# A change to a kernel

A Trainium2 kernel in raw Bass. Each change is traced through the code before it is run; then its result is given, and at the end why.

## The inputs

From the reference program:

~~~python
kernel_name = 'mk_xattn_seq_d2_seqx_r8_ae75f2'
~~~

The reference program's inputs, by name, type and shape:

~~~text
x: float32 [4, 256, 256]
ctx_2048: float32 [4, 256, 256]
mask_1x1xSxS2_fc1: float32 [1, 1, 256, 256]
mask_Bx1xSxS2_ff1: float32 [4, 1, 256, 256]
L0_xattn_ln1_s: float32 [256]
L0_xattn_ln1_b: float32 [256]
L0_xattn_w_qkv: float32 [256, 768]
L0_xattn_b_qkv: float32 [768]
L0_xattn_w_ao: float32 [256, 256]
L0_xattn_b_ao: float32 [256]
L0_xattn_ln2_s: float32 [256]
L0_xattn_ln2_b: float32 [256]
L0_xattn_w_q: float32 [256, 256]
L0_xattn_b_q: float32 [256]
L0_xattn_w_kv: float32 [256, 512]
L0_xattn_b_kv: float32 [512]
L0_xattn_w_co: float32 [256, 256]
L0_xattn_b_co: float32 [256]
L0_xattn_ln3_s: float32 [256]
L0_xattn_ln3_b: float32 [256]
L0_xattn_w1: float32 [256, 1024]
L0_xattn_b1: float32 [1024]
L0_xattn_w2: float32 [1024, 256]
L0_xattn_b2: float32 [256]
L1_xattn_ln1_scale: float32 [256]
L1_xattn_ln1_offset: float32 [256]
L1_xattn_wq1: float32 [256, 2048]
L1_xattn_bq1: float32 [2048]
L1_xattn_wk1: float32 [256, 2048]
L1_xattn_bk1: float32 [2048]
L1_xattn_wv1: float32 [256, 2048]
L1_xattn_bv1: float32 [2048]
L1_xattn_wo1: float32 [2048, 256]
L1_xattn_bo1: float32 [256]
L1_xattn_bias_k1: float32 [1, 1, 16, 128]
L1_xattn_bias_v1: float32 [1, 1, 16, 128]
L1_xattn_ln2_scale: float32 [256]
L1_xattn_ln2_offset: float32 [256]
L1_xattn_wq2: float32 [256, 2048]
L1_xattn_bq2: float32 [2048]
L1_xattn_wk2: float32 [256, 2048]
L1_xattn_bk2: float32 [2048]
L1_xattn_wv2: float32 [256, 2048]
L1_xattn_bv2: float32 [2048]
L1_xattn_wo2: float32 [2048, 256]
L1_xattn_bo2: float32 [256]
L1_xattn_bias_k2: float32 [1, 1, 16, 128]
L1_xattn_bias_v2: float32 [1, 1, 16, 128]
L1_xattn_ln_mlp_scale: float32 [256]
L1_xattn_ln_mlp_offset: float32 [256]
L1_xattn_w_fc1: float32 [256, 1024]
L1_xattn_b_fc1: float32 [1024]
L1_xattn_w_fc2: float32 [1024, 256]
L1_xattn_b_fc2: float32 [256]
~~~

## The kernel

This version passes the check below. Parts that the changes do not touch are left out, as marked.

~~~python
from contextlib import ExitStack
import concourse.bass as bass
import concourse.mybir as mybir
P = 128
B, S, D = 4, 256, 256
TOK = B * S
NT = TOK // P
KD = D // P
QT = S // P
H0, HD0 = 16, 16
H1, HD1 = 16, 128
FF = 1024
# ... lines 13 to 19 left out
HG = P // HD0
TURN_LAG, PV_LAG = 3, 4
# ... lines 22 to 24 left out
for _name, _n in (("ln1_s", 2), ("ln1_b", 2), ("bq_s", 2), ("bk_s", 2), ("bv_s", 2), ("ln2_s", 2), ("ln2_b", 2),
                  ("bq_c", 2), ("bk_c", 2), ("bv_c", 2), ("ln3_s", 2), ("ln3_b", 2), ("b1", 8),
# ... lines 27 to 32 left out
def build(nc, x_in, enc_in, mask_self, mask_cross, consts, vec_in, row_in, w_qkv_in, w_ao_in, w_q_in, w_kv_in,
# ... lines 34 to 39 left out
    with ExitStack() as ctx:
        def sb(name, shape, dt=f32):
            return in_turn.enter_context(nc.sbuf_tensor(name, shape, dt))
        def sem(name):
            return ctx.enter_context(nc.semaphore(name))
        in_turn = ctx
        x_acc = sb("x_acc", [P, NT, D])
        encT = sb("encT", [P, KD, TOK], f32)
        encTh = sb("encTh", [P, KD, TOK], f32r)
        encTl = sb("encTl", [P, KD, TOK], f32r)
        const = sb("const", [P, P + HG])
        ident = const[:, 0:P]
        head_rows = [const[:, P + j:P + j + 1] for j in range(HG)]
        vec = sb("vec", [P, NVEC])
# ... lines 54 to 59 stand in the diff
        rstd = sb("rstd", [P, NT])
        xn = sb("xn", [P, NT, D])
        w_up = sb("w_up", [P, KD, FF])
        w_down = sb("w_down", [P, NF, D])
        hT = sb("hT", [P, KD, TOK])
        raw_qk = [sb(f"raw_qk{i}", [P, 2, KD, HD1]) for i in range(2)]
        raw_v = sb("raw_v", [P, KD, 2 * HD1])
        raw_o = sb("raw_o", [P, 2, D])
        raw_vb = sb("raw_vb", [P, 2, 2 * HD1])
        bkh = sb("bkh", [P, PH * H1], f32r)
# ... lines 70 to 72 left out
        in_turn.close()
        in_turn = ctx
        ch = sb("ch", [P, 2, TOK], f32r)
        cl = sb("cl", [P, 2, TOK], f32r)
        first = ExitStack()
        in_turn = first
        w_qkv = sb("w_qkv", [P, KD, 3 * D])
        w_ao = sb("w_ao", [P, KD, D])
        w_q = sb("w_q", [P, KD, D])
        w_kv = sb("w_kv", [P, KD, 2 * D])
# ... lines 83 to 92 stand in the diff
        umin = sb("umin", [P, 2, QT])
        p0 = [sb(f"p0_{i}", [P, QT, S]) for i in range(2)]
# ... lines 95 to 101 stand in the diff
        hTh = sb("hTh", [P, KD, TOK], f32r)
        hTl = sb("hTl", [P, KD, TOK], f32r)
        wqk_h = [sb(f"wqk_h{i}", [P, 2, KD, HD1], f32r) for i in range(2)]
        wqk_l = [sb(f"wqk_l{i}", [P, 2, KD, HD1], f32r) for i in range(2)]
        wv_h = sb("wv_h", [P, KD, 2 * HD1], f32r)
        wv_l = sb("wv_l", [P, KD, 2 * HD1], f32r)
        wo_h = sb("wo_h", [P, 2, D], f32r)
        wo_l = sb("wo_l", [P, 2, D], f32r)
        v_bias = sb("v_bias", [P, 2 * HD1])
        qh = sb("qh", [P, 2, TOK], f32r)
# ... lines 112 to 125 left out
        bank = [ctx.enter_context(nc.psum_tensor(f"bank{i}", [P, CH], f32)) for i in range(8)]
        d_x, d_enc, d_const, d_vec, d_row = sem("d_x"), sem("d_enc"), sem("d_const"), sem("d_vec"), sem("d_row")
        d_m, d_w0, d_up = sem("d_m"), sem("d_w0"), sem("d_up")
        d_up2 = sem("d_up2")
        d_qk = [sem("d_qk0"), sem("d_qk1")]
        d_v, d_o, d_vb, d_out = sem("d_v"), sem("d_o"), sem("d_vb"), sem("d_out")
        init = sem("init")
        enc_mm, enc_ev = sem("enc_mm"), sem("enc_ev")
        enc_hi, enc_lo = sem("enc_hi"), sem("enc_lo")
        ln_st, ln_mv, ln_eps, ln_rstd, ln_xn = (sem(n) for n in ("ln_st", "ln_mv", "ln_eps", "ln_rstd", "ln_xn"))
        ln_mm, ln_ev = sem("ln_mm"), sem("ln_ev")
        hsp = sem("hsp")
        a_encb, a_mask = sem("a_encb"), sem("a_mask")
# ... lines 139 to 144 stand in the diff
        g_mm, g_hi, g_lo = sem("g_mm"), sem("g_hi"), sem("g_lo")
        v_mm, v_t, v_hi, v_lo = sem("v_mm"), sem("v_t"), sem("v_hi"), sem("v_lo")
        s_mm, s_max, s_nm, s_exp, s_rs, s_pn = (sem(n) for n in ("s_mm", "s_max", "s_nm", "s_exp", "s_rs", "s_pn"))
        t_mm, t_hi, t_lo = sem("t_mm"), sem("t_hi"), sem("t_lo")
        pv_mm, c_hi, c_lo = sem("pv_mm"), sem("c_hi"), sem("c_lo")
        o_mm, o_x = sem("o_mm"), sem("o_x")
        PAST = 4
        def start_counts(eng, *signals):
            for signal in signals:
                eng.sem_inc(signal, PAST)
        def col(name, i=0):
            return vec[:, ds(VEC[name] + i, 1)]
# ... lines 157 to 162 left out
        def before(a, kind, b):
            return (0, B - 1) if isinstance(a, int) and a == B else (kind, b - 1)
# ... lines 165 to 186 left out
        def _(sp):
# ... lines 188 to 190 left out
            for wt, src in ((w_qkv, w_qkv_in), (w_ao, w_ao_in), (w_q, w_q_in), (w_kv, w_kv_in), (w_co, w_co_in)):
                sp.dma_start(wt[:, :, :], src.rearrange("(k p) n -> p k n", p=P)).then_inc(d_w0, 16)
# ... lines 193 to 195 left out
            def load_pair(n, first):
                for i in range(2):
# ... lines 198 to 201 left out
                    if i == 0:
# ... lines 203 to 208 left out
                        sp.dma_start(raw_vb[:, :, :], vb_in[ds(n, 1)].rearrange(
                            "a (c m) -> a c m", c=2).to_broadcast([P, 2, 2 * HD1])).then_inc(d_vb, 16)
# ... lines 211 to 230 left out
                sp.dma_start(out[2 * j * P:(2 * j + 2) * P, :].rearrange("(t p) d -> p t d", p=P),
                             x_acc[:, 2 * j:2 * j + 2, :]).then_inc(d_out, 16)
            sp.wait_ge(d_out, 16 * (NT // 2))
        @block.gpsimd
        def _(pool):
            count_reg = pool.alloc_register()
            other_reg = pool.alloc_register()
            start_counts(pool, v_lo)
            pool.dma_start(const[:, :], consts).then_inc(d_const, 16)
            pool.dma_start(vec[:, :], vec_in).then_inc(d_vec, 16)
# ... lines 241 to 247 stand in the diff
                               ALU.mult, ALU.mult).then_inc(init, 1)
            pool.wait_ge(init, 4)
            pool.tensor_tensor(bkl[:, :], vec[:, VEC["bias_k"]:VEC["bias_k"] + PH * H1], bkh[:, :],
                               ALU.subtract).then_inc(init, 1)
            def layer_norm(call):
                c, t0, n, _ = call
                count = held(pool, count_reg, t0 + n)
                pool.wait_ge(init, 3)
                pool.wait_ge(ln_mv, count)
                pool.tensor_scalar(var_eps[:, 0:n], mean_var[:, 0:n, 1], 1.0, EPS, ALU.mult,
                                   ALU.add).then_inc(ln_eps, 1)
# ... lines 259 to 262 left out
            def key_rows(g, h, unit):
                if h % HG == 0:
                    count = held(pool, count_reg, unit + 1)
                else:
                    count = None
                if isinstance(g, int) and g < 4:
                    used = None
                else:
                    used = held(pool, other_reg, g - 3)
                pool.wait_ge(init, 3)
                if count is not None:
# ... lines 274 to 281 stand in the diff
                pool.wait_ge(init, 3)
                pool.wait_ge(a_rs, count)
                if turned is not None:
                    pool.wait_ge(a_tmm, turned)
                for t in range(QT):
                    pool.tensor_scalar(pn0[h % 4][:, t, :], p0[h % 2][:, t, :], rsum0[:, h % 4, t:t + 1], 1.0,
                                       ALU.mult, ALU.mult).then_inc(a_pn, 1)
            def attention0(a, kind, b, first, next):
                g = a * H0
                if first:
# ... lines 292 to 294 left out
                for s in range(H0):
                    if s + 2 < H0:
                        key_rows(g + s + 2, s + 2, a * 2 + (s + 2) // HG)
                    elif next is not None:
                        key_rows(g + s + 2, s + 2 - H0, a * 2 + 2)
                    if s >= 1:
                        normalise(g + s - 1, s - 1)
                    elif not first:
                        normalise(g - 1, H0 - 1)
                    if s == 5 and next is not None:
                        layer_norm(ln_l0(a + 1, 0))
                        if next[0] == 1:
                            pool.wait_ge(a_vmm, a * 2 + 2)
                            pool.tensor_copy(encb[:, :, :], encT[:, :, ds(next[1] * S, S)]).then_inc(a_encb, 1)
                if next is None:
                    normalise(g + H0 - 1, H0 - 1)
            all_l0(attention0)(pool)
            pool.tensor_scalar(encTh[:, :, :], encT[:, :, :], 1.0, 1.0, ALU.mult, ALU.mult).then_inc(enc_hi, 1)
            pool.wait_ge(enc_hi, 1)
            pool.tensor_tensor(encTl[:, :, :], encT[:, :, :], encTh[:, :, :], ALU.subtract).then_inc(enc_lo, 1)
            layer_norm(LN_MLP0)
            def split_lo(lo, raw, hi, s):
                pool.tensor_tensor(lo, raw, hi, ALU.subtract).then_inc(s, 1)
# ... lines 318 to 330 left out
            def key_bias(n, c, scores_done):
                count = held(pool, count_reg, PAST + scores_done)
                pool.wait_ge(init, 3)
                pool.wait_ge(s_mm, count)
                for dst, src in ((kh, bkh), (kl, bkl)):
                    pool.tensor_copy(dst[:, :, 2 * c:2 * c + 2, S:SP], src[:, ds(n * 2, 2)].unsqueeze(
                        2).unsqueeze(3).to_broadcast([P, 2, 2, 2])).then_inc(kb, 1)
            def norm(g, s):
                count = held(pool, count_reg, g + 1)
                turned = held(pool, other_reg, PAST + g - 1)
                pool.wait_ge(init, 3)
                pool.wait_ge(t_mm, turned)
                pool.wait_ge(s_rs, count)
                for t in range(QT):
                    pool.tensor_scalar(pn[s % 2][:, t, :], pr[s % 4][:, t, 0:S], rs[:, s % 4, t:t + 1], 1.0,
                                       ALU.mult, ALU.mult).then_inc(s_pn, 1)
            def value_lo(n, j):
                pool.wait_ge(v_hi, n * 4 + j + 1)
                pool.tensor_tensor(vl[:, 2 * j:2 * j + 2, :], vt[j % 2][:, :, :], vh[:, 2 * j:2 * j + 2, :],
                                   ALU.subtract).then_inc(v_lo, 1)
# ... lines 351 to 386 left out
                layer_norm(ln_l1(ph))
                value_lo(n0, 0)
                value_lo(n0, 1)
                pair(n0, True, False)
                with pool.Fori(1, PAIRS - 1) as p:
                    pair(n0 + p, False, False)
                pair(n0 + (PAIRS - 1), False, True)
            layer_norm(LN_MLP1)
        @block.scalar
# ... lines 396 to 401 stand in the diff
                for j in range(n // 2):
                    count = held(act, count_reg, t0 // 2 + j + 1)
                    act.wait_ge(d_vec, 16)
                    act.wait_ge(ln_mm, count)
# ... lines 406 to 422 stand in the diff
                act.activation(ct0[:, m, :], bank[4 + m][:, 0:S], ACT.Identity,
                               bias=col(("bv_s", "bv_c")[kind], m), scale=1.0).then_inc(a_cev, 1)
            def attention0(a, kind, b, first, next):
                g = a * H0
                def normed(a, kind):
                    names = (("ln1_s", "ln1_b"), ("ln2_s", "ln2_b"))[kind]
                    ln_out(ln_l0(a, 0), hb, lambda k: col(names[0], k), lambda k: col(names[1], k))
                def pt(g, h):
# ... lines 431 to 450 stand in the diff
                        vals((a * 2 + 1, 1))
                        if not first:
# ... lines 453 to 458 stand in the diff
                        context((a * 2, 0), kind)
                        if next is not None:
                            vals((a * 2 + 2, 0))
                if next is None:
                    for s in range(TURN_LAG):
                        pt(g + H0 + s - TURN_LAG, H0 + s - TURN_LAG)
                    context((a * 2 + 1, 1), kind)
            for j in range(NT // 2):
                act.wait_ge(enc_mm, j + 1)
                for k in range(KD):
                    act.activation(encT[:, k, 2 * j * P:(2 * j + 2) * P], bank[j % 2][:, k * S:(k + 1) * S],
                                   ACT.Copy).then_inc(enc_ev, 1)
            all_l0(attention0)(act)
            def mlp(call, m, func, scale, offset, bias):
                ln_out(call, hT, scale, offset)
                for c in range(TOK // CH):
                    for f in range(NF):
                        act.wait_ge(m_up, (2 * m + c) * NF + f + 1)
                        act.activation(gelu[:, f, :], bank[f % 4][:, :], func, bias=bias(f),
                                       scale=1.0).then_inc(m_gelu, 1)
            mlp(LN_MLP0, 0, ACT.Gelu_apprx_tanh, lambda k: col("ln3_s", k), lambda k: col("ln3_b", k),
                lambda f: col("b1", f))
            def proj_hi(n, i, turn=None):
                grp, head = n * 8 + (i if turn is None else turn), n * 2 + group_head(i)
# ... lines 483 to 486 left out
                if group_is_key(i):
                    act.activation(kh[:, hh, 2 * c:2 * c + 2, 0:S], bank[6][:, :].rearrange(
                        "p (b s) -> p b s", b=2), ACT.Identity, bias=col("bk", head), scale=1.0).then_inc(g_hi, 1)
                else:
                    act.activation(qh[:, hh, c * CH:(c + 1) * CH], bank[6][:, :], ACT.Identity,
                                   bias=col("bq", head), scale=1.0).then_inc(g_hi, 1)
            def split_hi(hi, raw, loaded, count, s):
                act.wait_ge(loaded, count)
                act.activation(hi, raw, ACT.Copy).then_inc(s, 1)
# ... lines 496 to 504 left out
            def value_hi(n, j):
                act.wait_ge(v_t, PAST + n * 4 + j + 1)
                act.activation(vh[:, 2 * j:2 * j + 2, :], vt[j % 2][:, :, :], ACT.Copy).then_inc(v_hi, 1)
            def pt_hi(g, s):
                act.wait_ge(t_mm, PAST + g + 1)
                act.activation(pth[s % 2][:, :, :], bank[4][:, :], ACT.Copy).then_inc(t_hi, 1)
            def ctx_hi(g, s, n):
# ... lines 512 to 515 left out
                act.activation(ch[:, hh, b * S:(b + 1) * S], bank[5][:, 0:S], ACT.Identity,
                               bias=col("bias_v", n * 2 + hh), scale=1.0).then_inc(c_hi, 1)
            def exps(g, s):
                act.wait_ge(s_nm, g + 1)
                for t in range(QT):
                    act.activation(pr[s % 4][:, t, :], bank[2 * (s % 2) + t][:, 0:S + 1], ACT.Exp,
                                   bias=nm[:, s % 4, t:t + 1], scale=float(HD1) ** -0.5,
# ... lines 523 to 555 left out
            with act.Fori(0, PH) as ph:
# ... lines 557 to 565 left out
                ln_out(ln_l1(ph), hT, lambda k: col("lnx_s", ph * 2 + k), lambda k: col("lnx_b", ph * 2 + k))
                act.wait_ge(ln_ev, ln_l1(ph)[1] + NT)
                act.activation(hTh[:, :, :], hT[:, :, :], ACT.Copy).then_inc(hsp, 1)
# ... lines 569 to 582 left out
            mlp(LN_MLP1, 1, ACT.Gelu, lambda k: col("lnm_s", k), lambda k: col("lnm_b", k),
                lambda f: col("b_fc1", f))
        @block.vector
        def _(dve):
# ... lines 587 to 599 left out
            def ln_rows(call):
                c, t0, n, x0 = call
                dve.wait_ge(ln_rstd, c + 1)
                for t in range(n):
                    if t == 0 and not (isinstance(c, int) and c == 0):
                        dve.wait_ge(ln_mm, t0 // 2)
                    dve.tensor_scalar(xn[:, t, :], x_acc[:, ds(x0 + t, 1), :].rearrange("p a d -> p (a d)"),
                                      mean_var[:, t, 0:1], rstd[:, t:t + 1], ALU.subtract,
                                      ALU.mult).then_inc(ln_xn, 1)
            def layer_norm(call):
                ln_stats(call)
# ... lines 611 to 619 stand in the diff
                    used = held(dve, other_reg, a * (2 * H0))
                    dve.wait_ge(d_x, 16)
                    dve.wait_ge(a_u, used)
                    dve.wait_ge(d_m, loaded)
                else:
                    dve.wait_ge(d_m, 16)
                dve.tensor_copy(msk[:, :, :], msk_next[:, :, :]).then_inc(a_mask, 1)
                dve.tensor_scalar(pen[:, :, :], msk_next[:, :, :], -MASKED, MASKED, ALU.mult,
                                  ALU.add).then_inc(a_mask, 1)
                dve.wait_ge(a_mask, i * 2 + 2)
            def add_out0(a, b):
                dve.wait_ge(a_omm, a + 1)
                xs = x_acc[:, ds(b * QT, QT), :]
                dve.tensor_tensor(xs, xs, bank[7][:, :].rearrange("p (t d) -> p t d", t=QT), ALU.add).then_inc(a_x, 1)
            def row_sums(g, h):
                dve.wait_ge(a_p, g * 2 + 2)
                dve.reciprocal(rsum0[:, h % 4, :], psum0[:, h % 4, :]).then_inc(a_rs, 1)
            def attention0(a, kind, b, first, next):
# ... lines 638 to 648 stand in the diff
                    if s >= 1 or not first:
                        row_sums(g - 1, (s - 1) % H0)
                    count = held(dve, count_reg, g + 1)
                    used = None if isinstance(g, int) and g < 2 else held(dve, other_reg, g * 2 - 2)
                    dve.wait_ge(a_mask, 2)
                    if used is not None:
                        dve.wait_ge(a_p, used)
                    dve.wait_ge(a_t, count)
# ... lines 657 to 664 stand in the diff
                            dve.wait_ge(d_x, 16)
                            dve.wait_ge(a_x, count)
                        ln_stats(ln_l0(a + 1, next[1]))
                    if s == 6 and next is not None:
# ... lines 669 to 678 stand in the diff
            dve.wait_ge(d_vec, 16)
            dve.wait_ge(d_const, 16)
            dve.wait_ge(enc_mm, NT // 2)
            all_l0(attention0)(dve)
            def mlp(call, m):
                layer_norm(call)
                for c in range(TOK // CH):
                    for j in range(2):
                        g = 2 * (2 * m + c) + j
                        dve.wait_ge(m_down, g + 1)
                        xs = x_acc[:, 4 * c + 2 * j:4 * c + 2 * j + 2, :]
                        dve.tensor_tensor(xs, xs, bank[4 + j][:, :].rearrange("p (t d) -> p t d", t=2),
                                          ALU.add).then_inc(m_x, 1)
            mlp(LN_MLP0, 0)
            dve.wait_ge(m_x, NT // 2)
            def proj_lo(n, i, turn=None):
                head, hh, c = n * 2 + group_head(i), group_head(i), i // 4
                dve.wait_ge(g_hi, n * 8 + (i if turn is None else turn) + 1)
                if group_is_key(i):
                    dve.scalar_tensor_tensor(out=kl[:, hh, 2 * c:2 * c + 2, 0:S],
                                             in0=bank[6][:, :].rearrange("p (b s) -> p b s", b=2),
                                             scalar=col("bk", head), in1=kh[:, hh, 2 * c:2 * c + 2, 0:S],
                                             op0=ALU.add, op1=ALU.subtract).then_inc(g_lo, 1)
                else:
                    dve.scalar_tensor_tensor(out=ql[:, hh, c * CH:(c + 1) * CH], in0=bank[6][:, :],
                                             scalar=col("bq", head), in1=qh[:, hh, c * CH:(c + 1) * CH],
                                             op0=ALU.add, op1=ALU.subtract).then_inc(g_lo, 1)
            def pt_lo(g, s):
                dve.wait_ge(t_hi, g + 1)
                dve.tensor_tensor(ptl[s % 2][:, :, :].rearrange("p t k -> p (t k)"), bank[4][:, :],
                                  pth[s % 2][:, :, :].rearrange("p t k -> p (t k)"), ALU.subtract).then_inc(t_lo, 1)
            def ctx_lo(g, s, n):
                hh, b = s % 2, s // 2
                dve.wait_ge(c_hi, g + 1)
                dve.scalar_tensor_tensor(out=cl[:, hh, b * S:(b + 1) * S], in0=bank[5][:, 0:S],
                                         scalar=col("bias_v", n * 2 + hh), in1=ch[:, hh, b * S:(b + 1) * S],
                                         op0=ALU.add, op1=ALU.subtract).then_inc(c_lo, 1)
            def row_max(g, s):
# ... lines 717 to 721 left out
                dve.tensor_scalar(nm[:, s % 4, :], mx[:, s % 4, :], -float(HD1) ** -0.5, None,
                                  ALU.mult).then_inc(s_nm, 1)
# ... lines 724 to 726 left out
            def values(n, j):
# ... lines 728 to 730 left out
                dve.tensor_tensor(vt[j % 2][:, :, :], bank[7][:, :].rearrange("p (t m) -> p t m", t=2),
                                  v_bias[:, :].unsqueeze(1).to_broadcast([P, 2, 2 * HD1]), ALU.add).then_inc(v_t, 1)
            def add_out(n, j):
                dve.wait_ge(o_mm, PAST + n * 4 + j + 1)
                xs = x_acc[:, 2 * j:2 * j + 2, :]
                dve.tensor_tensor(xs, xs, bank[7][:, :].rearrange("p (t d) -> p t d", t=2),
                                  ALU.add).then_inc(o_x, 1)
# ... lines 738 to 763 left out
            with dve.Fori(0, PH) as ph:
# ... lines 765 to 772 left out
                dve.tensor_tensor(hTl[:, :, :], hT[:, :, :], hTh[:, :, :], ALU.subtract).then_inc(hsp, 1)
# ... lines 774 to 787 left out
                ctx_lo(g + 7, 7, n)
                for j in range(1, B):
                    add_out(n, j)
                dve.wait_ge(o_x, PAST + (n0 + PAIRS) * 4)
            mlp(LN_MLP1, 1)
        @block.tensor
        def _(pe):
            count_reg = pe.alloc_register()
            other_reg = pe.alloc_register()
# ... lines 797 to 802 stand in the diff
                        last = pe.transpose(bank[bk][:, k * S + t * P:k * S + (t + 1) * P],
                                            src[:, 2 * j + t, k * P:(k + 1) * P], ident)
                last.then_inc(signal, 1)
            for j in range(NT // 2):
                if j >= 2:
                    pe.wait_ge(enc_ev, 2 * (j - 1))
                transposes(xn, j, j % 2, enc_mm)
            def layer_norm(call):
                _, t0, n, _ = call
# ... lines 812 to 816 left out
            def mm_bias(dst, r, first=True):
                pe.matmul(dst, ones[0:1, :], row[0:1, ds(r, 1), :].rearrange("p a d -> p (a d)"),
                          start=first, stop=False)
            def source(kind):
                return ((w_qkv, D, 2 * D, hb), (w_kv, 0, D, encb))[kind]
            def queries(unit, kind):
                u, m = unit
                wq = (w_qkv, w_q)[kind]
                for k in range(KD):
                    last = pe.matmul(bank[7 - m][:, 0:S], wq[:, k, m * P:(m + 1) * P], hb[:, k, :],
                                     start=(k == 0), stop=(k == KD - 1))
                last.then_inc(a_qmm, 1)
            def keys(unit, kind):
                u, m = unit
                w, koff, _, src = source(kind)
                for k in range(KD):
                    last = pe.matmul(bank[6 + m][:, 0:S], w[:, k, koff + m * P:koff + (m + 1) * P], src[:, k, :],
                                     start=(k == 0), stop=(k == KD - 1))
                last.then_inc(a_kmm, 1)
            def vals(unit, kind):
                u, m = unit
                w, _, voff, src = source(kind)
                for t in range(QT):
                    for k in range(KD):
                        last = pe.matmul(bank[7 - m][:, t * P:(t + 1) * P], src[:, k, t * P:(t + 1) * P],
                                         w[:, k, voff + m * P:voff + (m + 1) * P], start=(k == 0), stop=(k == KD - 1))
                last.then_inc(a_vmm, 1)
            def scores0(a, s):
# ... lines 845 to 856 stand in the diff
                if not (isinstance(g, int) and g < 2):
                    pe.wait_ge(a_tev, g - 1)
                for kt in range(QT):
                    for t in range(QT):
                        last = pe.transpose(bank[2 + h % 2][:, kt * S + t * P:kt * S + (t + 1) * P],
                                            pn0[h % 4][:, t, kt * P:(kt + 1) * P], ident)
                last.then_inc(a_tmm, 1)
            def pv0(a, h):
                g, m, j = a * H0 + h, h // HG, h % HG
                if j == 0:
                    pe.wait_ge(a_vev, a * 4 + 2 * m + 2)
                    if not (isinstance(a, int) and a == 0):
                        pe.wait_ge(a_cev, a * 2 + m - 1)
# ... lines 870 to 879 stand in the diff
                    pe.wait_ge(a_cev, a * 2 + 2)
                    if not (isinstance(a, int) and a == 0):
                        pe.wait_ge(a_x, a)
                mm_bias(bank[7][:, t * D:(t + 1) * D], kind)
                for k in range(KD):
                    last = pe.matmul(bank[7][:, t * D:(t + 1) * D], ct0[:, k, t * P:(t + 1) * P],
                                     (w_ao, w_co)[kind][:, k, :], start=False, stop=(k == KD - 1))
                if t == QT - 1:
                    last.then_inc(a_omm, 1)
            def attention0(a, kind, b, first, next):
                if first:
                    layer_norm(ln_l0(0, 0))
                    pe.wait_ge(ln_ev, 2)
                    queries((0, 0), 0)
                    keys((0, 0), 0)
                    pe.wait_ge(a_qev, 1)
                    vals((0, 0), 0)
                for s in range(H0):
                    scores0(a, s)
                    if s >= TURN_LAG:
                        turn0(a * H0 + s - TURN_LAG, s - TURN_LAG)
                    elif not first:
                        turn0(a * H0 + s - TURN_LAG, s - TURN_LAG + H0)
                    if s >= PV_LAG:
                        pv0(a, s - PV_LAG)
                    elif not first:
                        pv0(a - 1, s - PV_LAG + H0)
                    if s == 1:
                        queries((a * 2 + 1, 1), kind)
                    if s == 2:
                        pe.wait_ge(a_vev, a * 4 + 2)
                        keys((a * 2 + 1, 1), kind)
                    if s == 3:
                        pe.wait_ge(a_qev, a * 2 + 2)
                        vals((a * 2 + 1, 1), kind)
                    if s == 5:
                        pe.wait_ge(a_kev, a * 2 + 2)
                    if s in (5, 6) and not first:
                        out0(a - 1, before(a, kind, b)[0], s - 5)
                    if next is not None:
                        if s == 7:
                            pe.wait_ge(a_vev, a * 4 + 4)
                            layer_norm(ln_l0(a + 1, 0))
                        if s == 9:
# ... lines 924 to 926 left out
                            queries((a * 2 + 2, 0), next[0])
                        if s == 10:
                            if next[0] == 1:
                                pe.wait_ge(a_encb, a - (B - 2))
                            keys((a * 2 + 2, 0), next[0])
                        if s == 12:
                            pe.wait_ge(a_qev, a * 2 + 3)
                            vals((a * 2 + 2, 0), next[0])
                if next is None:
                    for s in range(H0, H0 + PV_LAG):
                        if s - TURN_LAG < H0:
                            turn0(a * H0 + s - TURN_LAG, s - TURN_LAG)
                        pv0(a, s - PV_LAG)
                    for t in range(QT):
                        out0(a, kind, t)
# ... lines 942 to 947 stand in the diff
                pe.wait_ge(ln_ev, call[1] + NT)
                for c in range(TOK // CH):
                    for f in range(NF):
                        n = (2 * m + c) * NF + f
                        if c > 0 or f >= 4:
                            pe.wait_ge(m_gelu, n - 3)
                        for k in range(KD):
                            last = pe.matmul(bank[f % 4][:, :], w_up[:, k, f * P:(f + 1) * P],
                                             hT[:, k, c * CH:(c + 1) * CH], start=(k == 0), stop=(k == KD - 1))
                        last.then_inc(m_up, 1)
                    pe.wait_ge(m_gelu, (2 * m + c + 1) * NF)
                    for j in range(2):
                        if c > 0:
                            pe.wait_ge(m_x, 2 * (2 * m + c) + j - 1)
                        for t in range(2):
                            dst = bank[4 + j][:, t * D:(t + 1) * D]
                            mm_bias(dst, bias_row)
                            for f in range(NF):
                                last = pe.matmul(dst, gelu[:, f, (2 * j + t) * P:(2 * j + t + 1) * P], w_down[:, f, :],
                                                 start=False, stop=(f == NF - 1))
# ... lines 968 to 977 stand in the diff
                for k in range(KD):
                    last = mm3(bank[6][:, :], wqk_h[hh][:, w, k, :], wqk_l[hh][:, w, k, :],
                               src_h[:, k, c * CH:(c + 1) * CH], src_l[:, k, c * CH:(c + 1) * CH],
                               k == 0, k == KD - 1)
                last.then_inc(g_mm, 1)
            def scores(g, s):
                hh, b = s % 2, s // 2
                pe.wait_ge(s_exp, PAST + g * 2 - 2)
                for t in range(QT):
                    at = b * S + t * P
                    last = mm3(bank[2 * (s % 2) + t][:, 0:SP], qh[:, hh, at:at + P], ql[:, hh, at:at + P],
                               kh[:, hh, b, :], kl[:, hh, b, :], True, True)
                last.then_inc(s_mm, 1)
            def turn(g, s):
                pe.wait_ge(t_lo, PAST + g)
                pe.wait_ge(s_pn, g * 2 + 2)
                for kt in range(QT):
                    for t in range(QT):
                        last = pe.transpose(bank[4][:, kt * S + t * P:kt * S + (t + 1) * P],
                                            pn[s % 2][:, t, kt * P:(kt + 1) * P], ident)
                last.then_inc(t_mm, 1)
            def pv(g, s, n):
# ... lines 1000 to 1004 left out
                for kt in range(QT):
                    last = mm3(bank[5][:, 0:S], vh[:, 2 * b + kt, hh * P:(hh + 1) * P],
                               vl[:, 2 * b + kt, hh * P:(hh + 1) * P], pth[s % 2][:, kt, :], ptl[s % 2][:, kt, :],
                               kt == 0, kt == QT - 1)
                last.then_inc(pv_mm, 1)
            def values(n, j, free, count):
                pe.wait_ge(free, PAST + count)
                for t in range(2):
                    at = (2 * j + t) * P
                    for k in range(KD):
                        last = mm3(bank[7][:, t * S:(t + 1) * S], encTh[:, k, at:at + P],
                                   encTl[:, k, at:at + P], wv_h[:, k, :], wv_l[:, k, :], k == 0, k == KD - 1)
                last.then_inc(v_mm, 1)
            def attn_out(n, j, free, count, bias_row=None):
# ... lines 1019 to 1023 left out
                for t in range(2):
                    at = (2 * j + t) * P
                    dst = bank[7][:, t * D:(t + 1) * D]
                    if bias_row is not None:
                        mm_bias(dst, bias_row)
                    for hh in range(2):
                        last = mm3(dst, ch[:, hh, at:at + P], cl[:, hh, at:at + P], wo_h[:, hh, :],
                                   wo_l[:, hh, :], bias_row is None and hh == 0, hh == 1)
# ... lines 1032 to 1122 left out
def kernel(**inputs):
# ... lines 1124 to 1133 left out
    packs = {
        "ln1_s": L0["ln1_s"], "ln1_b": L0["ln1_b"], "bq_s": bqkv[:D], "bk_s": bqkv[D:2 * D], "bv_s": bqkv[2 * D:],
        "ln2_s": L0["ln2_s"], "ln2_b": L0["ln2_b"], "bq_c": L0["b_q"], "bk_c": bkv[:D], "bv_c": bkv[D:],
# ... lines 1137 to 1146 left out
    rows_of = _np.arange(P)[:, None] // HD0 == _np.arange(HG)[None]
# ... lines 1148 to 1168 left out
    for name, v in feeds.items():
        v = _np.ascontiguousarray(v)
        arrays[f"in_{name}"] = v
        args.append(nc.dram_tensor(f"in_{name}", v.shape, _mybir.dt.from_np(v.dtype), kind="ExternalInput").ap())
    out = nc.dram_tensor("out_x", (TOK, D), _mybir.dt.float32, kind="ExternalOutput").ap()
# ... lines 1174 to 1176 left out
~~~

## The check

Each version is built for the chip and then run in the instruction-level simulator with its race detector on. The run must end, and the outputs must be finite and agree with the reference within bounds. A version can fail by a data race, a semaphore race, a deadlock, NaN or inf, wrong values, a read of memory that it has not written, or a refusal by the build. The simulator fills memory that was never written with NaN and refuses most reads of bytes that still belong to an earlier tile.

## Change 1, to the kernel above

~~~diff
--- before.py
+++ after.py
@@ -54,6 +54,7 @@
         row = sb("row", [1, len(ROWS), D])
         ones = sb("ones", [1, P])
         neg_half = sb("neg_half", [P, NT])
+        zeros = sb("zeros", [P, 1])
         stats = sb("stats", [P, NT, 6])
         mean_var = sb("mean_var", [P, NT, 2])
         var_eps = sb("var_eps", [P, NT])
@@ -83,10 +84,12 @@
         w_co = sb("w_co", [P, KD, D])
         hb = sb("hb", [P, KD, S])
         encb = sb("encb", [P, KD, S])
-        q0 = sb("q0", [P, KD, S])
-        kx = sb("kx", [P, KD, S])
-        kp = [sb(f"kp{i}", [P, S]) for i in range(4)]
-        v0 = sb("v0", [P, QT, H0, HD0 + P])
+        q0h, q0l = sb("q0h", [P, KD, S], f32r), sb("q0l", [P, KD, S], f32r)
+        kxh, kxl = sb("kxh", [P, KD, S], f32r), sb("kxl", [P, KD, S], f32r)
+        kph = [sb(f"kph{i}", [P, S], f32r) for i in range(4)]
+        kpl = [sb(f"kpl{i}", [P, S], f32r) for i in range(4)]
+        v0h = sb("v0h", [P, QT, H0, HD0 + P], f32r)
+        v0l = sb("v0l", [P, QT, H0, HD0 + P], f32r)
         msk_next, msk, pen = sb("msk_next", [P, QT, S]), sb("msk", [P, QT, S]), sb("pen", [P, QT, S])
         tm = [sb(f"tm{i}", [P, QT, S]) for i in range(2)]
         um = [sb(f"um{i}", [P, QT, S]) for i in range(2)]
@@ -95,7 +98,8 @@
         psum0 = sb("psum0", [P, 4, QT])
         rsum0 = sb("rsum0", [P, 4, QT])
         pn0 = [sb(f"pn0_{i}", [P, QT, S]) for i in range(4)]
-        pt0 = [sb(f"pt0_{i}", [P, QT, S]) for i in range(2)]
+        pt0h = [sb(f"pt0h{i}", [P, QT, S], f32r) for i in range(2)]
+        pt0l = [sb(f"pt0l{i}", [P, QT, S], f32r) for i in range(2)]
         ct0 = sb("ct0", [P, KD, S])
         first.close()
         in_turn = ctx
@@ -139,6 +143,8 @@
         a_qmm, a_qev, a_kmm, a_kev, a_vmm, a_vev = (sem(n) for n in ("a_qmm", "a_qev", "a_kmm", "a_kev", "a_vmm", "a_vev"))
         a_kp, a_s, a_t, a_u, a_p, a_rs, a_pn, a_tmm, a_tev, a_pv, a_cev = (sem(n) for n in (
             "a_kp", "a_s", "a_t", "a_u", "a_p", "a_rs", "a_pn", "a_tmm", "a_tev", "a_pv", "a_cev"))
+        a_qhi, a_khi, a_vhi, a_thi = (sem(n) for n in ("a_qhi", "a_khi", "a_vhi", "a_thi"))
+        a_zero = sem("a_zero")
         a_omm, a_x = sem("a_omm"), sem("a_x")
         m_up, m_gelu, m_down, m_x = (sem(n) for n in ("m_up", "m_gelu", "m_down", "m_x"))
         w_qk, w_v, w_o, w_vb, kb = (sem(n) for n in ("w_qk", "w_v", "w_o", "w_vb", "kb"))
@@ -241,7 +247,7 @@
             pool.dma_start(row[:, :, :], row_in).then_inc(d_row, 16)
             pool.memset(ones[:, :], 1.0).then_inc(init, 1)
             pool.memset(neg_half[:, :], -0.5).then_inc(init, 1)
-            pool.memset(v0[:, :, :, HD0:HD0 + P], 0.0).then_inc(init, 1)
+            pool.memset(zeros[:, :], 0.0).then_inc(init, 1)
             pool.wait_ge(init, 3)
             pool.wait_ge(d_vec, 16)
             pool.tensor_scalar(bkh[:, :], vec[:, VEC["bias_k"]:VEC["bias_k"] + PH * H1], 1.0, 1.0,
@@ -274,8 +280,9 @@
                     pool.wait_ge(a_kev, count)
                 if used is not None:
                     pool.wait_ge(a_s, used)
-                pool.tensor_scalar(kp[h % 4][:, :], kx[:, h // HG, :], head_rows[h % HG], 1.0, ALU.mult,
-                                   ALU.mult).then_inc(a_kp, 1)
+                for dst, src in ((kph, kxh), (kpl, kxl)):
+                    pool.tensor_scalar(dst[h % 4][:, :], src[:, h // HG, :], head_rows[h % HG],
+                                       -float(HD0) ** -0.5, ALU.mult, ALU.mult).then_inc(a_kp, 1)
             def normalise(g, h):
                 count = held(pool, count_reg, g + 1)
                 turned = None if isinstance(g, int) and g < 4 else held(pool, other_reg, g - 3)
@@ -396,6 +403,10 @@
         def _(act):
             count_reg = act.alloc_register()
             start_counts(act, s_exp)
+            act.wait_ge(init, 3)
+            for t in (v0h, v0l):
+                act.activation(t[:, :, :, HD0:HD0 + P], zeros[:, 0:1].unsqueeze(2).unsqueeze(3).to_broadcast(
+                    [P, QT, H0, P]), ACT.Copy).then_inc(a_zero, 1)
             act.wait_ge(d_vec, 16)
             def ln_out(call, dst, scale, offset):
                 _, t0, n, _ = call
@@ -406,17 +417,22 @@
                     for k in range(KD):
                         act.activation(dst[:, k, 2 * j * P:(2 * j + 2) * P], bank[6 + j % 2][:, k * S:(k + 1) * S],
                                        ACT.Identity, bias=offset(k), scale=scale(k)).then_inc(ln_ev, 1)
+            def queries(unit, kind):
+                u, m = unit
+                act.wait_ge(a_qmm, u + 1)
+                act.activation(q0h[:, m, :], bank[7 - m][:, 0:S], ACT.Identity,
+                               bias=col(("bq_s", "bq_c")[kind], m), scale=1.0).then_inc(a_qhi, 1)
             def keys(unit, kind):
                 u, m = unit
                 act.wait_ge(a_kmm, u + 1)
-                act.activation(kx[:, m, :], bank[6 + m][:, 0:S], ACT.Identity,
-                               bias=col(("bk_s", "bk_c")[kind], m), scale=1.0).then_inc(a_kev, 1)
+                act.activation(kxh[:, m, :], bank[6 + m][:, 0:S], ACT.Identity,
+                               bias=col(("bk_s", "bk_c")[kind], m), scale=1.0).then_inc(a_khi, 1)
             def vals(unit):
                 u, m = unit
                 act.wait_ge(a_vmm, u + 1)
                 for t in range(QT):
-                    act.activation(v0[:, t, m * HG:(m + 1) * HG, 0:HD0], bank[7 - m][:, t * P:(t + 1) * P].rearrange(
-                        "p (h d) -> p h d", h=HG), ACT.Copy).then_inc(a_vev, 1)
+                    act.activation(v0h[:, t, m * HG:(m + 1) * HG, 0:HD0], bank[7 - m][:, t * P:(t + 1) * P].rearrange(
+                        "p (h d) -> p h d", h=HG), ACT.Copy).then_inc(a_vhi, 1)
             def context(unit, kind):
                 u, m = unit
                 act.wait_ge(a_pv, u * HG + HG)
@@ -431,20 +447,23 @@
                     act.wait_ge(a_tmm, g + 1)
                     if not (isinstance(g, int) and g < 2):
                         act.wait_ge(a_pv, g - 1)
-                    act.activation(pt0[h % 2][:, :, :], bank[2 + h % 2][:, :], ACT.Copy).then_inc(a_tev, 1)
+                    act.activation(pt0h[h % 2][:, :, :], bank[2 + h % 2][:, :], ACT.Copy).then_inc(a_thi, 1)
                 if first:
                     normed(0, 0)
+                    queries((0, 0), 0)
                     keys((0, 0), 0)
                     vals((0, 0))
                 for s in range(H0):
+                    if s >= TURN_LAG or not first:
+                        pt(g + s - TURN_LAG, (s - TURN_LAG) % H0)
                     act.wait_ge(a_u, (g + s) * 2 + 2)
                     if not (isinstance(g, int) and g + s < 2):
                         act.wait_ge(a_pn, (g + s) * 2 - 2)
                     for t in range(QT):
                         act.activation(p0[s % 2][:, t, :], um[s % 2][:, t, :], ACT.Exp, bias=umin[:, s % 2, t:t + 1],
                                        scale=-1.0, accum_out=psum0[:, s % 4, t:t + 1]).then_inc(a_p, 1)
-                    if s >= TURN_LAG or not first:
-                        pt(g + s - TURN_LAG, (s - TURN_LAG) % H0)
+                    if s == 1:
+                        queries((a * 2 + 1, 1), kind)
                     if s == 2:
                         keys((a * 2 + 1, 1), kind)
                     if s == 4:
@@ -453,6 +472,8 @@
                             context((a * 2 - 1, 1), before(a, kind, b)[0])
                     if s == 7 and next is not None:
                         normed(a + 1, next[0])
+                    if s == 9 and next is not None:
+                        queries((a * 2 + 2, 0), next[0])
                     if s == 10 and next is not None:
                         keys((a * 2 + 2, 0), next[0])
                     if s == 12:
@@ -611,9 +632,25 @@
                 ln_rows(call)
             def queries(unit, kind):
                 u, m = unit
-                dve.wait_ge(a_qmm, u + 1)
-                dve.tensor_scalar(q0[:, m, :], bank[7 - m][:, 0:S], col(("bq_s", "bq_c")[kind], m),
-                                  -float(HD0) ** -0.5, ALU.add, ALU.mult).then_inc(a_qev, 1)
+                dve.wait_ge(a_qhi, u + 1)
+                dve.scalar_tensor_tensor(out=q0l[:, m, :], in0=bank[7 - m][:, 0:S], scalar=col(("bq_s", "bq_c")[kind], m),
+                                         in1=q0h[:, m, :], op0=ALU.add, op1=ALU.subtract).then_inc(a_qev, 1)
+            def keys(unit, kind):
+                u, m = unit
+                dve.wait_ge(a_khi, u + 1)
+                dve.scalar_tensor_tensor(out=kxl[:, m, :], in0=bank[6 + m][:, 0:S], scalar=col(("bk_s", "bk_c")[kind], m),
+                                         in1=kxh[:, m, :], op0=ALU.add, op1=ALU.subtract).then_inc(a_kev, 1)
+            def vals(unit):
+                u, m = unit
+                for t in range(QT):
+                    dve.wait_ge(a_vhi, u * 2 + t + 1)
+                    dve.tensor_tensor(v0l[:, t, m * HG:(m + 1) * HG, 0:HD0], bank[7 - m][:, t * P:(t + 1) * P].rearrange(
+                        "p (h d) -> p h d", h=HG), v0h[:, t, m * HG:(m + 1) * HG, 0:HD0],
+                        ALU.subtract).then_inc(a_vev, 1)
+            def pt(g, h):
+                dve.wait_ge(a_thi, g + 1)
+                dve.tensor_tensor(pt0l[h % 2][:, :, :].rearrange("p t k -> p (t k)"), bank[2 + h % 2][:, :],
+                                  pt0h[h % 2][:, :, :].rearrange("p t k -> p (t k)"), ALU.subtract).then_inc(a_tev, 1)
             def take_mask(i, a):
                 if i > 0:
                     loaded = held(dve, count_reg, i * 16 + 16)
@@ -638,11 +675,25 @@
                 if first:
                     layer_norm(ln_l0(0, 0))
                     queries((0, 0), 0)
+                    keys((0, 0), 0)
+                    vals((0, 0))
                     take_mask(0, 0)
                 elif kind == 1:
                     take_mask(b + 1, a)
                 for s in range(H0):
                     g = a * H0 + s
+                    if s == 2:
+                        queries((a * 2 + 1, 1), kind)
+                    if s == 3:
+                        keys((a * 2 + 1, 1), kind)
+                    if s == 5:
+                        vals((a * 2 + 1, 1))
+                    if s == 10 and next is not None:
+                        queries((a * 2 + 2, 0), next[0])
+                    if s == 11 and next is not None:
+                        keys((a * 2 + 2, 0), next[0])
+                    if s == 13 and next is not None:
+                        vals((a * 2 + 2, 0))
                     dve.wait_ge(a_s, g + 1)
                     dve.tensor_tensor(tm[s % 2][:, :, :].rearrange("p t k -> p (t k)"), bank[s % 2][:, :],
                                       msk[:, :, :].rearrange("p t k -> p (t k)"), ALU.mult).then_inc(a_t, 1)
@@ -657,8 +708,8 @@
                     for t in range(QT):
                         dve.tensor_tensor_reduce(um[s % 2][:, t, :], tm[s % 2][:, t, :], pen[:, t, :], 1.0,
                                                  3.0e38, ALU.add, ALU.min, umin[:, s % 2, t:t + 1]).then_inc(a_u, 1)
-                    if s == 1:
-                        queries((a * 2 + 1, 1), kind)
+                    if s >= TURN_LAG or not first:
+                        pt(g - TURN_LAG, (s - TURN_LAG) % H0)
                     if s == 4 and next is not None:
                         if next[0] == 1:
                             count = held(dve, count_reg, a - 2)
@@ -669,10 +720,10 @@
                         ln_rows(ln_l0(a + 1, next[1]))
                     if s == 7 and not first:
                         add_out0(a - 1, before(a, kind, b)[1])
-                    if s == 9 and next is not None:
-                        queries((a * 2 + 2, 0), next[0])
                 if next is None:
                     row_sums(a * H0 + H0 - 1, H0 - 1)
+                    for s in range(H0 - TURN_LAG, H0):
+                        pt(a * H0 + s, s)
                     add_out0(a, b)
                     dve.wait_ge(a_x, a + 1)
             dve.wait_ge(d_x, 16)
@@ -797,6 +848,10 @@
             start_counts(pe, s_mm, g_mm, v_mm, o_mm, pv_mm, t_mm)
             pe.wait_ge(d_const, 16)
             pe.wait_ge(d_enc, 16)
+            def mm3(dst, lh, ll, rh, rl, start, stop):
+                pe.matmul(dst, lh, rh, start=start, stop=False)
+                pe.matmul(dst, ll, rh, start=False, stop=False)
+                return pe.matmul(dst, lh, rl, start=False, stop=stop)
             def transposes(src, j, bk, signal):
                 for k in range(KD):
                     for t in range(2):
@@ -845,12 +900,12 @@
                 g = a * H0 + s
                 if s % HG == 0:
                     pe.wait_ge(a_qev, a * 2 + s // HG + 1)
-                pe.wait_ge(a_kp, g + 1)
+                pe.wait_ge(a_kp, g * 2 + 2)
                 if not (isinstance(g, int) and g < 2):
                     pe.wait_ge(a_t, g - 1)
                 for t in range(QT):
-                    last = pe.matmul(bank[s % 2][:, t * S:(t + 1) * S], q0[:, s // HG, t * P:(t + 1) * P],
-                                     kp[s % 4][:, :], start=True, stop=True)
+                    last = mm3(bank[s % 2][:, t * S:(t + 1) * S], q0h[:, s // HG, t * P:(t + 1) * P],
+                               q0l[:, s // HG, t * P:(t + 1) * P], kph[s % 4][:, :], kpl[s % 4][:, :], True, True)
                 last.then_inc(a_s, 1)
             def turn0(g, h):
                 pe.wait_ge(a_pn, g * 2 + 2)
@@ -870,10 +925,9 @@
                 pe.wait_ge(a_tev, g + 1)
                 at = h * (HD0 + P) - j * HD0
                 for kt in range(QT):
-                    last = pe.matmul(bank[4 + m][:, 0:S],
-                                     v0[:, kt, :, :].rearrange("p h d -> p (h d)")[:, at:at + P],
-                                     pt0[h % 2][:, kt, :], start=(j == 0 and kt == 0),
-                                     stop=(j == HG - 1 and kt == QT - 1))
+                    vals_h, vals_l = (v[:, kt, :, :].rearrange("p h d -> p (h d)")[:, at:at + P] for v in (v0h, v0l))
+                    last = mm3(bank[4 + m][:, 0:S], vals_h, vals_l, pt0h[h % 2][:, kt, :], pt0l[h % 2][:, kt, :],
+                               j == 0 and kt == 0, j == HG - 1 and kt == QT - 1)
                 last.then_inc(a_pv, 1)
             def out0(a, kind, t):
                 if t == 0:
@@ -942,6 +996,7 @@
             pe.wait_ge(d_w0, 5 * 16)
             pe.wait_ge(d_row, 16)
             pe.wait_ge(init, 3)
+            pe.wait_ge(a_zero, 2)
             all_l0(attention0)(pe)
             def mlp(call, m, bias_row):
                 layer_norm(call)
@@ -968,10 +1023,6 @@
                         last.then_inc(m_down, 1)
             pe.wait_ge(d_up, 32)
             mlp(LN_MLP0, 0, 2)
-            def mm3(dst, lh, ll, rh, rl, start, stop):
-                pe.matmul(dst, lh, rh, start=start, stop=False)
-                pe.matmul(dst, ll, rh, start=False, stop=False)
-                return pe.matmul(dst, lh, rl, start=False, stop=stop)
             def proj(n, i):
                 hh, c, w = group_head(i), i // 4, int(group_is_key(i))
                 src_h, src_l = ((hTh, hTl), (encTh, encTl))[w]
~~~

### Trace

1. The hunks, in order.
- New tile `zeros` [P,1].
- `q0`, `kx`, `kp`, `v0` become f32r hi/lo pairs, and `pt0` becomes `pt0h`/`pt0l`.
- New semaphores `a_qhi`, `a_khi`, `a_vhi`, `a_thi`, `a_zero`.
- Pool memsets `zeros` in place of the `v0` pad.
- `key_rows` writes `kph` and `kpl` with the scale folded in, two `a_kp` increments per head.
- ACT fills the pads of `v0h`/`v0l` and signals `a_zero`.
- ACT gains `queries`. Its `keys`, `vals` and `pt` write hi halves and signal the `*hi` semaphores. `pt` moves ahead of the Exp in each step.
- DVE gains lo-half `queries`, `keys`, `vals`, `pt`. These now increment `a_qev`, `a_kev`, `a_vev`, `a_tev`, at steps 2, 3, 5, 10, 11, 13 and at each step's end.
- PE: `mm3` moves up, `scores0` waits `a_kp >= g*2+2`, `pv0` uses `mm3`, and a wait on `a_zero` is added.

2. Space and operands. Extra bytes per partition: q 2048, kx 2048, kp 4096, v0 2·16·144·4 = 18432, pt0 4096, zeros 4. That is about 30 KiB in the `first` scope. The total cannot be formed, since lines 70 to 72 and 112 to 125 are left out. Each new DVE op takes one tensor from PSUM and one from SBUF, in the shape of `proj_lo` and `pt_lo`. Pool touches SBUF only. The Trainium skill does not say whether a zero-step broadcast input is allowed on ACT.

3. Pads. `init` reaches 3 after `ones`, `neg_half` and `zeros`, and only then can `bkh` add to it, because `pool.wait_ge(init, 3)` precedes it. ACT waits `init >= 3` before reading `zeros`. PE waits `a_zero >= 2` before any `pv0`. The window `at = h*144 - j*16` reads the previous head's pad, and both tiles have it written.

4. Counts. `a_kp`: two increments per head, and the wait is `g*2+2`, so g=0 needs 2 and g=17 needs 36. `a_qev`, `a_kev` and `a_tev` still get one increment per unit or head. `a_vev` still gets two per unit. DVE `vals` waits `a_vhi >= u*2+t+1`: for u=1 that is 3 then 4, matching ACT's two increments per unit. The numbers agree.

5. Deadlock from the new order? DVE `queries(u=1)` at the top of step 2 needs ACT step 1, which needs `a_u >= 4` from DVE step 1 and `a_qmm >= 2` from PE step 1. Both are earlier. PE step 3 waits `a_qev >= 2` after `scores0(3)`, and DVE supplies it before waiting for `a_s >= 3`. PE step 5 waits `a_kev >= 2` (DVE step 3), step 7 waits `a_vev >= 4` (DVE step 5), step 12 waits `a_qev >= 3` (DVE step 10). ACT `pt(g-3)` at the top of step s needs `turn0` at PE step s and `a_pv >= g-4` from PE step s-1. That `pv0` needs `a_tev` from DVE's end of step s-2. Every wait points backward. In the tail, `turn0(13..15)` and DVE's closing `pt` loop alternate through `a_tev` and `a_thi` without a cycle.

6. Banks 2/3 and `pt0`. `turn0(g)` waits `a_tev >= g-1`, which is DVE's read of the bank for head g-2, itself behind `a_thi`. ACT overwrites `pt0h[h%2]` after `a_pv >= g-1`, and DVE overwrites `pt0l` after `a_thi >= g+1`, so both follow `pv0(g-2)`. This ring is closed.

7. Banks 6/7: every reader is now two engines, and DVE reads one step later than ACT. Uses within one attention `a`:
- s=1 `queries(m=1)` writes bank 6. DVE reads it at step 2.
- s=2 `keys(m=1)` writes bank 7 after `a_vev >= a*4+2`, the DVE read of `vals(m=0)` in bank 7. Closed.
- s=3 `vals(m=1)` writes bank 6 after `a_qev >= a*2+2`. Closed.
- s=5 `out0` writes bank 7 after `a_kev >= a*2+2`. Closed.
- s=7 the layer norm writes bank 6 after `a_vev >= a*4+4`. Closed.
- s=9 `queries(m=0)` writes bank 7. Its waits are in lines 924 to 926, which are left out.
- s=10 `keys(m=0)` writes bank 6, whose last reader is ACT's `ln_out`, unchanged.
- s=12 `vals(m=0)` writes bank 7 after `a_qev >= a*2+3`. Closed.
- Next attention, s=1: `queries(m=1)` writes bank 6, last filled by `keys(m=0)` at s=10.

8. Is that last reuse ordered after DVE's `keys` read? `if s == 1: queries(...)` has no wait of its own. `scores0(a+1, 0)` waits `a_kp >= g*2+2`, and `key_rows` for `h % HG == 0` waits `a_kev >= unit+1`, which DVE now signals after reading bank 6. PE's sequencer passes that wait before issuing the s=1 matmuls. The same chain covers a=0, where `keys((0,0))` fills bank 6. In the prologue `vals((0,0))` reuses bank 7 after `a_qev >= 1`.

9. ACT and DVE on one bank at once? The Trainium skill's page "PSUM — Partial Sum Buffer" states that two engines on one bank and quadrant collide even when both only read, and even on disjoint columns. For `queries`, `keys` and `pt`, ACT makes one read and DVE waits for its completion. `vals` differs: ACT issues two reads of `bank[7-m]`, columns 0:128 for t=0 and 128:256 for t=1, each incrementing `a_vhi`. DVE's t=0 read waits only `a_vhi >= u*2+1`. For u=0, DVE reaches `vals((0,0))` after `keys((0,0),0)` and waits for `a_vhi >= 1`. That fires when ACT's t=0 read completes, while ACT's t=1 read of bank 7 is starting or running. Nothing earlier on DVE covers `a_vhi >= 2`: `a_khi` comes before `vals` on ACT. So the DVE read of bank 7 columns 0:128 and the ACT read of columns 128:256, all 128 partitions, are unordered. The same holds for u=1 at step 5 on bank 6 (waits 3, ACT's second read gives 4) and for step 13. This is a PSUM bank conflict, first in the prologue.

10. SBUF write-after-read. ACT overwrites `q0h[:,1]` after `a_qmm`, a matmul later in PE order than the scores that read it, and matmuls complete in order per the page "TensorE: Matmul & The Clock Gate". `v0h` for m=1 follows `a_vmm` at s=3, after `pv0(a-1, 14)` at s=2 and `pv0(a-1, 15)` at s=3, which precedes `vals` in that step. `kxh[:,0]` is rewritten after `a_kmm` at s=10, past `scores0(7)`'s `a_kp` wait. The lo halves follow through the `*hi` waits. `kph` slots keep the `a_s >= g-3` wait.

11. Values. The scale -0.25 moves from q to both key halves and is exact. `mm3` drops only the lo·lo term. In `pv0`, `start` is set only at j=0, kt=0. In `scores0` each t opens with `start=True` on disjoint columns after the earlier group has finished. The arithmetic holds.

12. Weighing. Counts, order and values close. An SBUF overflow at build cannot be judged from the printed lines. The printed lines do show an unordered ACT and DVE access to one PSUM bank in `vals`, met in the first attention's prologue. The forecast is a data race of the bank-conflict kind.

Verdict before the run: it fails with a data race (chance of passing: 30 in 100).

### Result

The version failed with a data race.

~~~text
PsumBankConflict: PSUM bank conflict (core 0): DVE READ(bank7) and the earlier Activation READ(bank7) both use PSUM bank 7, partitions 0-31, and nothing orders them: the earlier instruction is Activation instruction #16 and engine DVE is only synchronized with Activation instructions through #15.
Prior Instruction I-1798 : ACT Activation out=[dt.float32r@v0h_set+2304:[[4608, 128], [144, 8], [1, 16]]] in=[dt.float32@bank7_set+128:[[512, 128], [1, 128]], 0, 1, 0] func=ActivationFunctionType.Copy  update:S[a_vhi]++1
Current Instruction I-3856 : DVE TensorTensor wait:S[a_vhi]>=1 out=[dt.float32r@v0l_set:[[4608, 128], [144, 8], [1, 16]]] in=[dt.float32@bank7_set:[[512, 128], [1, 128]], dt.float32r@v0h_set:[[4608, 128], [144, 8], [1, 16]]] op=AluOpType.subtract  update:S[a_vev]++1
~~~

## Trying a fix

Step 9 found this: Activation #16 is the t=1 read of `bank7` that raises `a_vhi` to 2, while DVE's t=0 subtract waits only for `a_vhi` >= 1, covering #15. The repair must wait for both reads; the one helper serves banks 6 and 7.

~~~diff
--- before.py
+++ after.py
@@ -643,6 +643,6 @@
             def vals(unit):
                 u, m = unit
+                dve.wait_ge(a_vhi, u * 2 + 2)
                 for t in range(QT):
-                    dve.wait_ge(a_vhi, u * 2 + t + 1)
                     dve.tensor_tensor(v0l[:, t, m * HG:(m + 1) * HG, 0:HD0], bank[7 - m][:, t * P:(t + 1) * P].rearrange(
                         "p (h d) -> p h d", h=HG), v0h[:, t, m * HG:(m + 1) * HG, 0:HD0],
~~~

DVE now starts on the bank only after ACT's second read, for every unit. ACT issues both reads after the same `a_vmm` wait and needs nothing from DVE between them, so no cycle arises. The total 2u+2 equals the last old wait, and `a_vev` still gets two increments. The remaining risk is a second fault hidden behind this early one, most likely in left-out lines such as 924 to 926, or in reused `first` memory. Chance of passing: 80 in 100.

The patched version passed the check.

The pass confirms that waiting for both ACT reads closes the conflict, and that no second fault shows in the simulator; the patched version was not run on a chip. The patch cures the fault and keeps the hi/lo split. It gives up only the overlap of DVE's t=0 subtract with ACT's t=1 read, which is the overlap that the bank rule forbids. The left-out lines named in the forecast stayed as they were.

## Why change 1 failed

The deciding rule is in the Trainium skill's page "PSUM — Partial Sum Buffer": two engines may not use one bank and quadrant at once, even when both only read and the columns differ. Before the change DVE did not read the values from that bank, and PE's next write waited on `a_vev`, then incremented by ACT. A chip would be harmed wherever the reads overlap in time: the page reports a collision error and wrong data.

The trace in hindsight. Step 9 decided it. One claim is false as written: step 7 opens by saying that every reader of banks 6/7 is now two engines, but the layer norm's output is still read by ACT's `ln_out` alone and `out0`'s by DVE's `add_out0` alone. This did not affect the verdict. Step 7 left the s=9 reuse of bank 7 open because its waits are left out, and step 2 left open the space total and the zero-step broadcast input on ACT. The run reached the simulator, so the build accepted both the space and that operand. The patched version keeps all of those lines and passed, so the race detector also finds the s=9 reuse ordered.

To carry over. When a change adds a second engine reading a PSUM bank that another engine reads in several instructions, check that each access by one engine is ordered, before or after, against each access by the other to that bank and quadrant. Where the second engine is to read after the first, as here, it is enough that its first read waits for the last access that the first engine makes to that bank and quadrant before the bank is refilled, and that the refill waits for the second engine's reads. A per-slice wait on disjoint columns does not keep them apart.
